# A change to a kernel

A Trainium2 kernel in raw Bass. Each change is traced through the code before it is run; then its result is given, and at the end why.

## The inputs

The reference program's inputs, by name, type and shape:

~~~text
x: float32 [625, 256]
src: int32 [20625]
dst: int32 [20625]
edge_weight: float32 [20625]
L0_gnn_W1: float32 [256, 256]
L0_gnn_b1: float32 [256]
L0_gnn_g1: float32 [256]
L0_gnn_be1: float32 [256]
L0_gnn_W2: float32 [256, 256]
L0_gnn_b2: float32 [256]
L0_gnn_g2: float32 [256]
L0_gnn_be2: float32 [256]
L0_gnn_eps: float32 [1]
L0_mix_Wqkv: float32 [768, 256]
L0_mix_bqkv: float32 [768]
L0_mix_Wproj: float32 [256, 256]
L0_mix_bproj: float32 [256]
L0_mix_temperature: float32 [1, 8, 1, 1]
L0_ffn_gate_w: float32 [256, 8]
L0_ffn_gate_b: float32 [8]
L0_ffn_W1: float32 [8, 256, 512]
L0_ffn_b1: float32 [8, 512]
L0_ffn_W2: float32 [8, 512, 256]
L0_ffn_b2: float32 [8, 256]
~~~

## The kernel

This version passes the check below. Parts that the changes do not touch are left out, as marked.

~~~python
from contextlib import ExitStack
import concourse.bass as bass
from concourse import mybir
F32 = mybir.dt.float32
BF16 = mybir.dt.bfloat16
F16 = mybir.dt.float16
I32 = mybir.dt.int32
ALU = mybir.AluOpType
ACT = mybir.ActivationFunctionType
AX = mybir.AxisListType
RMAX = bass.bass_isa.ReduceOp.max
N = 625
H, D = 8, 32
D1 = D + 1
C = 256
NT, R = 5, 125
KC = C // 128
HALF = 313
NP = 2 * HALF
E = 20625
NX, HID = 8, 512
MC = HID // 128
LN_EPS = 1e-5
GROUP = 7
GROUPS = 3
TILES_REG = GROUP * GROUPS
REGIONS = H
TILES = TILES_REG * REGIONS
REAL_TILES = -(-E // 128)
STEP = 81
WIN = 18
BEFORE = 6
KEYS = WIN * NT
TILE_OFF = [(j * 128 * N) // E for j in range(TILES_REG)]
REG_NODES = TILE_OFF[-1] + WIN
REG_COLS = REG_NODES * NT
AW = STEP * (REGIONS - 1) + REG_NODES
COL = {n: i for i, n in enumerate(["gb1", "gb1_", "gg1", "gg1_", "gbe1", "gbe1_",
                                   "gb2", "gb2_", "gg2", "gg2_", "gbe2", "gbe2_"])}
COL_FB1 = 12
COLS = COL_FB1 + NX * MC
ROW_BQKV, ROW_BPROJ, ROW_GB, ROW_TEMP, ROW_EPS = 0, 768, 1024, 1032, 1040
ROWS = 1041
CST_ID, CST_IOTA, CST_KEY = 0, 128, 256
CST_RANK = CST_KEY + TILES
CST_DST = CST_RANK + NX
CSTS = CST_DST + N
SCALE2 = float(D) ** 0.5
SCALE = float(D) ** 0.25
SHIFT = SCALE2
REST = 2.0 * (float(D) - 0.5 * SCALE2 * SCALE2)
def graph_layer(nc, x, esrc, edst, ew, cst, cols, rows, wqkvT, wprojT, gw1, gw2, gatew, fw1, fw2, fb2, out):
    with ExitStack() as ctx:
        def sb(name, shape, dt=F32):
            return ctx.enter_context(nc.sbuf_tensor(name, shape, dt))
        def sem(name):
            return ctx.enter_context(nc.semaphore(name))
        ps = ctx.enter_context(nc.psum_tensor("ps", [128, 8, 512], F32))
        ps16 = ps[:, :, :].bitcast(F16)
        TS = R + 1
        x_sb = sb("x_sb", [R, NT, C])
        cst_sb = sb("cst_sb", [128, CSTS])
        cols_sb = sb("cols_sb", [128, COLS])
# ... lines 64 to 70 left out
        gw2_sb = sb("gw2_sb", [128, KC, C])
        gatew_sb = sb("gatew_sb", [128, KC, NX])
        fb2_sb = sb("fb2_sb", [NX, C])
        fw1_sb = sb("fw1_sb", [128, 2, KC, HID])
        fw2_sb = sb("fw2_sb", [128, 2, MC, C])
        ident = cst_sb[:, CST_ID:CST_ID + 128]
        iota = cst_sb[:, CST_IOTA:CST_IOTA + 128]
        ident16 = sb("ident16", [128, 128], F16)
# ... lines 79 to 86 left out
        ones = sb("ones", [128, 32])
        rest_c = sb("rest_c", [128, R])
        zeros = sb("zeros", [128, 512], BF16)
# ... lines 90 to 97 left out
        any_p = sb("any_p", [128, 1])
        any_all = sb("any_all", [128, 1])
        flag = sb("flag", [128, 1], I32)
        oh_src = sb("oh_src", [128, GROUPS, GROUP, R])
        oh_key = sb("oh_key", [128, GROUPS, GROUP, KEYS])
        oh_dst = sb("oh_dst", [128, GROUPS, GROUP, KEYS])
        A = sb("A", [R, NT, AW])
        full_dst = oh_key[:, 0:1].rearrange("p g q k -> p (g q k)")
        full_src = sb("full_src", [128, R])
        in_chunk = sb("in_chunk", [128, TILES])
        qk = sb("qk", [R, NT, 2 * C])
        v1 = sb("v1", [R, NT, H, D1])
        ss = sb("ss", [R, NT, 2 * H])
        nrm = sb("nrm", [R, NT, 2 * H])
        qT = sb("qT", [128, H, NP], F16)
        kT = sb("kT", [128, H, NP], F16)
        work = sb("work", [128, 2 * NT * NP])
        sq = work[0:R, 0:NT * 2 * C].rearrange("p (t c) -> p t c", t=NT)
        split = work[0:R, 0:NT * 4 * C].bitcast(F16).rearrange("p (t a h s d) -> p t a h s d", t=NT, a=2, h=H, s=4)
        P = work[0:R, :].rearrange("p (s k n) -> p s k n", s=2, k=NT)
        act_h = work[:, 0:2 * MC * NP].rearrange("p (s m n) -> p s m n", s=2, m=MC)
        temp = sb("temp", [128, 2])
        vrest = sb("vrest", [R, H * D1])
        ysum = sb("ysum", [R, 2, NT, D1])
# ... lines 122 to 134 left out
        acc = sb("acc", [R, NT, C])
        x2n = y
        x2T = xnT
        prob = sb("prob", [R, NT, NX])
        red = sb("red", [R, NT])
        rank1 = sb("rank1", [R, NT, NX])
        top1 = sb("top1", [R, NT, NX])
        rest = sb("rest", [R, NT, NX])
        top2 = sb("top2", [R, NT, NX])
        cw = sb("cw", [R, NT, NX])
        cwe = sb("cwe", [R, NX, NT])
        cwT = sb("cwT", [NX, N])
        cst_in, rows_in, cols_in, edges_in = (sem(n) for n in ("cst_in", "rows_in", "cols_in", "edges_in"))
        x_in = [sem(f"x_in{t}") for t in range(NT)]
        wqkv_in, wsmall_in = sem("wqkv_in"), sem("wsmall_in")
        fw_in = [sem("fw_in0"), sem("fw_in1")]
        out_done = sem("out_done")
        consts_set = sem("consts_set")
        dve_step = sem("dve_step")
        ln_var, ln_std, xn_ready = sem("ln_var"), sem("ln_std"), sem("xn_ready")
# ... lines 155 to 164 left out
        adj_zeroed, adj_ready, chunk_set = sem("adj_zeroed"), sem("adj_ready"), sem("chunk_set")
        scores_ready, squares_ready, pv_done, head_step, y_ready, yT_ps, yT_ready = (
            sem(n) for n in ("scores_ready", "squares_ready", "pv_done", "head_step", "y_ready", "yT_ps", "yT_ready"))
# ... lines 168 to 172 left out
        x2n_ready, x2T_ps, x2T_ready = sem("x2n_ready"), sem("x2T_ps"), sem("x2T_ready")
        gate_ps, logits_ready, exp_ready, cw_ready = sem("gate_ps"), sem("logits_ready"), sem("exp_ready"), sem("cw_ready")
        cwT_ps, cwT_ready, bias_ps = sem("cwT_ps"), sem("cwT_ready"), sem("bias_ps")
        up_ps, gelu_ready, down_ps, down_added = sem("up_ps"), sem("gelu_ready"), sem("down_ps"), sem("down_added")
        MIX = (2, 3, 6, 7, 2)
        block = ctx.enter_context(nc.Block())
        @block.sync
        def _(sp):
            for t in range(NT):
                sp.dma_start(x_sb[:, t, :], x[t * R:(t + 1) * R, :]).then_inc(x_in[t], 16)
            sp.dma_start(src_i[:, :], esrc[:, :]).then_inc(edges_in, 16)
            sp.dma_start(dst_i[:, :], edst[:, :]).then_inc(edges_in, 16)
            sp.dma_start(w_sb[:, :], ew[:, :]).then_inc(edges_in, 16)
            sp.dma_start(wqkv_sb[:, :, :], wqkvT.rearrange("(k p) n -> p k n", p=128)).then_inc(wqkv_in, 16)
            sp.dma_start(cols_sb[:, :], cols[:, :]).then_inc(cols_in, 16)
            for dst, src in ((wproj_sb, wprojT), (gw1_sb, gw1), (gw2_sb, gw2), (gatew_sb, gatew)):
                sp.dma_start(dst[:, :, :], src.rearrange("(k p) n -> p k n", p=128)).then_inc(wsmall_in, 16)
            sp.dma_start(fb2_sb[:, :], fb2[:, :]).then_inc(wsmall_in, 16)
            for s in range(2):
                sp.dma_start(fw1_sb[:, s], fw1[s].rearrange("(k p) n -> p k n", p=128)).then_inc(fw_in[s], 16)
                sp.dma_start(fw2_sb[:, s], fw2[s].rearrange("(k p) n -> p k n", p=128)).then_inc(fw_in[s], 16)
            with sp.Fori(0, NX // 2 - 1) as i:
                for s in range(2):
                    sp.wait_ge(down_ps, (i * 2 + s + 1) * NT)
                    w1 = fw1[bass.ds(i * 2 + 2 + s, 1)].rearrange("e (k p) n -> p (e k) n", p=128)
                    w2 = fw2[bass.ds(i * 2 + 2 + s, 1)].rearrange("e (k p) n -> p (e k) n", p=128)
                    sp.dma_start(fw1_sb[:, s], w1).then_inc(fw_in[s], 16)
                    sp.dma_start(fw2_sb[:, s], w2).then_inc(fw_in[s], 16)
            for t in range(NT):
                sp.wait_ge(down_added, NX * NT + t + 1)
                sp.dma_start(out[t * R:(t + 1) * R, :], acc[:, t, :]).then_inc(out_done, 16)
            sp.wait_ge(out_done, 16 * NT)
        @block.gpsimd
        def _(pool):
            nc.gpsimd.memset(A[:, :, :], 0.0).then_inc(adj_zeroed, 1)
            for t in range(NT):
                pool.wait_ge(lo_ready, t + 1)
                nc.gpsimd.tensor_copy(split[:, t, 0, :, 2, :], split[:, t, 0, :, 1, :])
                nc.gpsimd.tensor_copy(split[:, t, 1, :, 3, :], split[:, t, 1, :, 1, :]).then_inc(split_ready, 1)
            pool.wait_ge(edges_in, 48)
            with pool.Fori(0, H // 2) as i:
                for n in range(2 * GROUPS):
                    g = n % GROUPS
                    pool.wait_ge(key_ready, i * (2 * GROUPS) + (n + 1))
                    pool.wait_ge(group_free, i * (2 * GROUPS) + (n + 1))
                    wt = w_sb[:, bass.ds(i * (2 * TILES_REG) + n * GROUP, GROUP)]
                    nc.gpsimd.tensor_tensor(oh_dst[:, g], oh_key[:, g], wt.unsqueeze(2).to_broadcast([128, GROUP, KEYS]),
                                            ALU.mult).then_inc(dst_ready, 1)
            pool.wait_ge(any_ready, 1)
            nc.gpsimd.partition_all_reduce(any_all[:, :], any_p[:, :], 128, RMAX).then_inc(flag_max, 1)
        @block.scalar
        def _(act):
            act.dma_start(cst_sb[:, :], cst[:, :]).then_inc(cst_in, 16)
            act.dma_start(rows_sb[:, :], rows.partition_broadcast(128)).then_inc(rows_in, 16)
            act.wait_ge(consts_set, 8)
            act.wait_ge(ln_var, 1)
            nc.scalar.activation(std[0:R, :], mv[0:R, :, 1], ACT.Sqrt, bias=eps_c[0:R, :]).then_inc(ln_std, 1)
            for t in range(NT):
                act.wait_ge(xT_ps, t + 1)
                nc.scalar.copy(xnT[:, :, t * R:(t + 1) * R],
                               ps[:, 2 + t % 2, 0:KC * R].rearrange("p (m r) -> p m r", m=KC)).then_inc(xT_ready, 1)
            for t in range(NT):
                act.wait_ge(qkv_ready, t + 1)
                nc.scalar.activation(sq[:, t, :], qk[:, t, :], ACT.Square).then_inc(sq_ready, 1)
            act.wait_ge(ss_ready, 1)
            nc.scalar.activation(nrm[:, :, 0:H], ss[:, :, 0:H], ACT.Sqrt, scale=SCALE2).then_inc(nrm_ready, 1)
            nc.scalar.activation(nrm[:, :, H:2 * H], ss[:, :, H:2 * H], ACT.Sqrt).then_inc(nrm_ready, 1)
            for t in range(NT):
                act.wait_ge(qk_normed, t + 1)
                for a in range(2):
                    nc.scalar.copy(split[:, t, a, :, 0::3 - a, :][:, :, 0:2],
                                   qk[:, t, a * C:(a + 1) * C].rearrange("p (h d) -> p h d", d=D)
                                   .unsqueeze(2).to_broadcast([R, H, 2, D])).then_inc(hi_ready, 1)
            for t in range(NT):
                act.wait_ge(qkT_ps, t + 1)
                for a, buf in ((0, qT), (1, kT)):
                    bank = ps16[:, 2 * (t % 2) + a, 0:H * TS].rearrange("p (h r) -> p h r", h=H)
                    nc.scalar.copy(buf[:, :, t * R:(t + 1) * R], bank[:, :, 0:R]).then_inc(qkT_ready, 1)
            act.wait_ge(rows_in, 16)
            with act.Fori(0, H // 2) as i:
                for s in range(2):
                    nc.scalar.copy(temp[0:R, s:s + 1],
                                   rows_sb[0:R, bass.ds(i * 2 + (ROW_TEMP + s), 1)]).then_inc(temp_ready, 1)
                    act.wait_ge(temp_ready, i * 2 + (s + 1))
                    act.wait_ge(pv_done, i * 2 + (s + 1))
# ... lines 258 to 263 left out
            def y_out():
                for t in range(NT):
                    act.wait_ge(yT_ps, t + 1)
                    nc.scalar.copy(yT[:, :, t * R:(t + 1) * R],
                                   ps[:, 2 + t % 2, 0:KC * R].rearrange("p (m r) -> p m r", m=KC)).then_inc(yT_ready, 1)
            def linear_out(layer):
                for m in range(KC):
                    act.wait_ge(lin_ps, layer * KC + m + 1)
                    if layer == 1 and m == 0:
                        act.wait_ge(bn_ready, 1)
                    b = cols_sb[:, (COL["gb1"] if layer == 0 else COL["gb2"]) + m:][:, 0:1]
                    nc.scalar.activation(hT[:, m, :].rearrange("p (a n) -> p a n", a=2), ps[:, 4 * m:4 * m + 2, 0:HALF],
                                         ACT.Identity, bias=b).then_inc(lin_ready, 1)
            def bn_std(layer):
                act.wait_ge(bvar_ready, layer + 1)
                nc.scalar.activation(bstd[:, :], bmv[:, :, 1], ACT.Sqrt, bias=eps_c[:, :]).then_inc(bstd_ready, 1)
            act.wait_ge(cols_in, 16)
            y_out()
            linear_out(0)
            bn_std(0)
            linear_out(1)
            bn_std(1)
            act.wait_ge(ln_var, 2)
            nc.scalar.activation(std[0:R, :], mv[0:R, :, 1], ACT.Sqrt, bias=eps_c[0:R, :]).then_inc(ln_std, 1)
            for t in range(NT):
                act.wait_ge(x2T_ps, t + 1)
                nc.scalar.copy(x2T[:, :, t * R:(t + 1) * R],
                               ps[:, t % 2, 0:KC * R].rearrange("p (m r) -> p m r", m=KC)).then_inc(x2T_ready, 1)
            act.wait_ge(logits_ready, 1)
            nc.scalar.activation(prob[:, :, :], prob[:, :, :], ACT.Exp).then_inc(exp_ready, 1)
            with act.Fori(0, NX // 2) as i:
                for s in range(2):
                    for m in range(MC):
                        g = s * MC + m
                        act.wait_ge(up_ps, i * (2 * MC) + g + 1)
                        b = cols_sb[:, bass.ds(i * (2 * MC) + (COL_FB1 + g), 1)]
                        nc.scalar.activation(act_h[:, s, m, :].rearrange("p (a n) -> p a n", a=2),
                                             ps[:, 2 * (m % 2):2 * (m % 2) + 2, 0:HALF],
                                             ACT.Gelu, bias=b).then_inc(gelu_ready, 1)
        @block.vector
        def _(dve):
            steps = [0]
            def then(ins):
                steps[0] += 1
                ins.then_inc(dve_step, 1)
                dve.wait_ge(dve_step, steps[0])
            nc.vector.memset(eps_c[:, :], LN_EPS).then_inc(consts_set, 1)
            nc.vector.memset(zeros[:, :], 0.0).then_inc(consts_set, 1)
            nc.vector.memset(shift_c[:, :], SHIFT).then_inc(consts_set, 1)
            nc.vector.memset(ones[:, :], 1.0).then_inc(consts_set, 1)
            nc.vector.memset(rest_c[:, :], REST).then_inc(consts_set, 1)
            for buf in (xnT, qT):
                nc.vector.memset(buf[:, :, N:NP], 0.0).then_inc(consts_set, 1)
            nc.vector.memset(v1[:, :, :, D:D1].rearrange("p t h o -> p t (h o)"), 1.0).then_inc(consts_set, 1)
            dve.wait_ge(consts_set, 8)
            def row_norm(src, dst, ready, layer):
                for t in range(NT):
# ... lines 321 to 329 left out
                for t in range(NT):
                    nc.vector.tensor_scalar(dst[:, t, :], src[:, t, :], mv[0:R, t, 0:1], rstd[0:R, t:t + 1],
                                            ALU.subtract, ALU.mult).then_inc(ready, 1)
            row_norm(x_sb, xn, xn_ready, 0)
            dve.wait_ge(edges_in, 48)
            dve.wait_ge(cst_in, 16)
            nc.vector.tensor_copy(ident16[:, :], ident)
            nc.vector.tensor_copy(srcf[:, :], src_i[:, :])
            then(nc.vector.tensor_copy(dstf[:, :], dst_i[:, :]))
            then(nc.vector.tensor_scalar(chunk[:, :], srcf[:, :], float(R), None, ALU.is_ge))
            for c in range(2, NT):
# ... lines 341 to 348 left out
            nc.vector.tensor_tensor(w_out[:, :], out_win[:, :], w_sb[:, :], ALU.mult)
            nc.vector.reduce_max(any_p[:, :], out_win[:, 0:REAL_TILES], AX.X).then_inc(any_ready, 1)
            dve.wait_ge(rows_in, 16)
            for t in range(NT):
# ... lines 353 to 355 left out
                nc.vector.tensor_tensor(v1[:, t, :, 0:D],
                                        ps[0:R, 5 + 2 * (t % 2), 0:256].rearrange("p (h d) -> p h d", d=D),
                                        rows_sb[0:R, ROW_BQKV + 512:ROW_BQKV + 768].rearrange("p (h d) -> p h d", d=D),
                                        ALU.add).then_inc(qkv_ready, 1)
            for t in range(NT):
                dve.wait_ge(sq_ready, t + 1)
# ... lines 362 to 380 left out
            def add_region(i, r):
                dve.wait_ge(region_ps, i * 2 + (r + 1))
                dve.wait_ge(region_added, i * 2 + (r + 2))
                span = A[:, :, bass.ds(i * (2 * STEP) + r * STEP, REG_NODES)]
                nc.vector.tensor_tensor(span, span, ps[0:R, r, 0:REG_COLS].rearrange("p (d c) -> p c d", c=NT),
                                        ALU.add).then_inc(region_added, 1)
# ... lines 387 to 445 left out
            def aggregate():
                for m in range(KC):
                    dve.wait_ge(agg_ps, m + 1)
                    nc.vector.scalar_tensor_tensor(gT[:, m, :].rearrange("p (a n) -> p a n", a=2),
                                                   xnT[:, m, :].rearrange("p (a n) -> p a n", a=2), eps1[:, :],
                                                   ps[:, 4 * m:4 * m + 2, 0:HALF], ALU.mult, ALU.add).then_inc(agg_ready, 1)
# ... lines 452 to 476 left out
            for t in range(NT):
                dve.wait_ge(mix_ps, t + 1)
                nc.vector.tensor_tensor(acc[:, t, :], acc[:, t, :], ps[0:R, MIX[t], 0:C],
                                        ALU.add).then_inc(mix_added, 1)
            dve.wait_ge(mix_added, NT)
            row_norm(acc, x2n, x2n_ready, 1)
# ... lines 483 to 486 left out
            def per_row(op_out, a, b, op):
                then(nc.vector.tensor_tensor(op_out, a, b[:, :].unsqueeze(2).to_broadcast([R, NT, NX]), op))
# ... lines 489 to 496 left out
            def first_max(src, dst):
                then(nc.vector.tensor_reduce(red[:, :], src[:, :, :], AX.X, ALU.max))
                per_row(rank1[:, :, :], src[:, :, :], red, ALU.is_equal)
                then(nc.vector.tensor_tensor(rank1[:, :, :], rank1[:, :, :], rank, ALU.mult))
                then(nc.vector.tensor_reduce(red[:, :], rank1[:, :, :], AX.X, ALU.max))
                per_row(dst[:, :, :], rank1[:, :, :], red, ALU.is_equal)
            first_max(prob, top1)
            then(nc.vector.scalar_tensor_tensor(rest[:, :, :], top1[:, :, :], -2.0, prob[:, :, :], ALU.mult, ALU.add))
            first_max(rest, top2)
            then(nc.vector.tensor_tensor(top1[:, :, :], top1[:, :, :], top2[:, :, :], ALU.add))
            then(nc.vector.tensor_tensor(cw[:, :, :], top1[:, :, :], prob[:, :, :], ALU.mult))
            nc.vector.tensor_copy(cwe[:, :, :], cw[:, :, :].rearrange("p t e -> p e t")).then_inc(cw_ready, 1)
            dve.wait_ge(cwT_ps, 1)
            nc.vector.tensor_copy(cwT[:, 0:4 * R], ps[0:NX, 7, 0:4 * R])
            nc.vector.tensor_copy(cwT[:, 4 * R:N], ps[0:NX, 6, 0:R]).then_inc(cwT_ready, 1)
            for t in range(NT):
                dve.wait_ge(bias_ps, t + 1)
                nc.vector.tensor_tensor(acc[:, t, :], acc[:, t, :],
                                        ps[0:R, 4 + t % 4, 0:C], ALU.add).then_inc(down_added, 1)
            with dve.Fori(0, NX // 2) as i:
                for s in range(2):
                    for t in range(NT):
                        dve.wait_ge(down_ps, i * (2 * NT) + (s * NT + t + 1))
                        wcol = cwe[:, :, :].rearrange("p e t -> p (e t)")[:, bass.ds(i * (2 * NT) + (s * NT + t), 1)]
                        nc.vector.scalar_tensor_tensor(acc[:, t, :], ps[0:R, 4 + t % 4, 0:C],
                                                       wcol, acc[:, t, :], ALU.mult, ALU.add).then_inc(down_added, 1)
        @block.tensor
        def _(pe):
            pe.sem_inc(group_free, GROUPS)
            pe.sem_inc(region_added, 2)
            pe.sem_inc(squares_ready, 2)
            pe.sem_inc(pv_done, 2)
            pe.sem_inc(gelu_ready, 2)
            pe.wait_ge(cst_in, 16)
            pe.wait_ge(consts_set, 8)
            for t in range(NT):
                pe.wait_ge(xn_ready, t + 1)
# ... lines 534 to 567 left out
            def scores(i, s, kt):
                u = s * NT + kt
                pe.wait_ge(squares_ready, i * (2 * NT) + (u + 1))
                head = i * 2 + s
                for a in range(2):
                    last = nc.tensor.matmul(ps[0:R, 2 + 2 * (u % 2) + a, 0:HALF],
                                            kT_flat[:, bass.ds(head * NP + kt * R, R)],
                                            qT_flat[:, bass.ds(head * NP + a * HALF, HALF)], start=True, stop=True)
                last.then_inc(scores_ready, 1)
# ... lines 577 to 585 left out
            def weigh(i, s):
                pe.wait_ge(squares_ready, i * (2 * NT) + ((s + 1) * NT + 2))
                for qt in range(NT):
                    for kt in range(NT):
                        last = nc.tensor.matmul(ps[0:R, 6 + s, qt * D1:(qt + 1) * D1], P[:, s, kt, qt * R:(qt + 1) * R],
                                                v1_flat[:, bass.ds(kt * (H * D1) + (i * 2 + s) * D1, D1)],
                                                start=(kt == 0), stop=(kt == NT - 1))
                last.then_inc(pv_done, 1)
# ... lines 594 to 652 left out
            def mix_attention(t):
                for k in range(KC):
                    nc.tensor.matmul(ps[0:R, MIX[t], 0:C], yT[:, k, t * R:(t + 1) * R], wproj_sb[:, k, :],
                                     start=(k == 0), stop=False, skip_group_check=True)
            def mix_gin(t):
                for m in range(KC):
                    last = nc.tensor.matmul(ps[0:R, MIX[t], m * 128:(m + 1) * 128], gT[:, m, t * R:(t + 1) * R], ident,
                                            start=False, stop=(m == KC - 1), skip_group_check=True)
                last.then_inc(mix_ps, 1)
# ... lines 662 to 687 left out
            for t in range(NT):
                pe.wait_ge(x2n_ready, t + 1)
                if t >= 2:
                    pe.wait_ge(x2T_ready, t - 1)
# ... lines 692 to 698 left out
                    last = nc.tensor.matmul(ps[0:R, 7, t * NX:(t + 1) * NX], x2T[:, k, t * R:(t + 1) * R],
                                            gatew_sb[:, k, :], start=(k == 0), stop=(k == KC - 1))
            last.then_inc(gate_ps, 1)
            pe.wait_ge(cw_ready, 1)
            for t in range(NT):
                o = ps[0:NX, 7, t * R:(t + 1) * R] if t < 4 else ps[0:NX, 6, 0:R]
                last = nc.tensor.transpose(o, cw[:, t, :], ident[0:R, 0:R])
            last.then_inc(cwT_ps, 1)
            pe.wait_ge(cwT_ready, 1)
            for t in range(NT):
                if t == 4:
                    pe.wait_ge(down_added, 1)
                nc.tensor.matmul(ps[0:R, 4 + t % 4, 0:C], cwT[:, t * R:(t + 1) * R],
                                 fb2_sb[:, :], start=True, stop=True).then_inc(bias_ps, 1)
            with pe.Fori(0, NX // 2) as i:
                for s in range(2):
                    pe.wait_ge(fw_in[s], i * 32 + 32)
                    for m in range(MC):
                        g = s * MC + m
                        pe.wait_ge(gelu_ready, i * (2 * MC) + (g + 1))
                        for k in range(KC):
                            for a in range(2):
                                last = nc.tensor.matmul(ps[:, 2 * (m % 2) + a, 0:HALF],
                                                        fw1_sb[:, s, k, m * 128:(m + 1) * 128],
                                                        x2T[:, k, a * HALF:(a + 1) * HALF],
                                                        start=(k == 0), stop=(k == KC - 1))
                        last.then_inc(up_ps, 1)
                    pe.wait_ge(gelu_ready, i * (2 * MC) + ((s + 1) * MC + 2))
                    for t in range(NT):
                        if t == 0 or t == 4:
                            pe.wait_ge(down_added, i * (2 * NT) + (s * NT + NT + t // 4))
                        for k in range(MC):
                            last = nc.tensor.matmul(ps[0:R, 4 + t % 4, 0:C],
                                                    act_h[:, s, k, t * R:(t + 1) * R], fw2_sb[:, s, k, :],
                                                    start=(k == 0), stop=(k == MC - 1))
                        last.then_inc(down_ps, 1)
def kernel(**inputs):
    import numpy as np
    import concourse.bacc as bacc
    from concourse.bass_utils import run_bass_kernel_spmd
    a = {k: np.asarray(v) for k, v in inputs.items()}
    f32 = np.float32
    def edge_tiles(v, fill):
        pad = np.full(TILES * 128, fill, v.dtype)
        pad[:E] = v
        return np.ascontiguousarray(pad.reshape(TILES, 128).T)
    cst = np.zeros((128, CSTS), f32)
    cst[:, CST_ID:CST_ID + 128] = np.eye(128, dtype=f32)
    cst[:, CST_IOTA:CST_IOTA + 128] = np.arange(128, dtype=f32)
    first = [STEP * (t // TILES_REG) + TILE_OFF[t % TILES_REG] for t in range(TILES)]
    cst[:, CST_KEY:CST_KEY + TILES] = np.array([NT * (BEFORE - f) for f in first], f32)
    cst[:, CST_RANK:CST_RANK + NX] = np.arange(NX, 0, -1, dtype=f32)
    cst[:, CST_DST:CST_DST + N] = np.arange(N, dtype=f32)
    def by_partition(v):
        return v.reshape(-1, 128).T
    cols = np.concatenate([by_partition(a["L0_gnn_" + k]) for k in ("b1", "g1", "be1", "b2", "g2", "be2")]
                          + [by_partition(a["L0_ffn_b1"].reshape(-1))], axis=1)
    rows = np.concatenate([a["L0_mix_bqkv"], a["L0_mix_bproj"], a["L0_ffn_gate_b"],
                           a["L0_mix_temperature"].reshape(-1), a["L0_gnn_eps"]])
    arrays = {
        "x": a["x"], "esrc": edge_tiles(a["src"], 0), "edst": edge_tiles(a["dst"], N - 1),
        "ew": edge_tiles(a["edge_weight"], 0), "cst": cst, "cols": cols, "rows": rows,
        "wqkvT": a["L0_mix_Wqkv"].T, "wprojT": a["L0_mix_Wproj"].T, "gw1": a["L0_gnn_W1"], "gw2": a["L0_gnn_W2"],
        "gatew": a["L0_ffn_gate_w"], "fw1": a["L0_ffn_W1"], "fw2": a["L0_ffn_W2"], "fb2": a["L0_ffn_b2"],
    }
    arrays = {k + "_dram": np.ascontiguousarray(v) for k, v in arrays.items()}
    nc = bacc.Bacc("TRN2", target_bir_lowering=False, num_devices=1)
    args = [nc.dram_tensor(k, v.shape, mybir.dt.from_np(v.dtype), kind="ExternalInput").ap() for k, v in arrays.items()]
    out = nc.dram_tensor("out_dram", (N, C), F32, kind="ExternalOutput").ap()
    graph_layer(nc, *args, out)
    r = run_bass_kernel_spmd(nc, [arrays], core_ids=[0])
    return r.results[0]["out_dram"]
~~~

## The check

Each version is built for the chip and then run in the instruction-level simulator with its race detector on. The run must end, and the outputs must be finite and agree with the reference within bounds. A version can fail by a data race, a semaphore race, a deadlock, NaN or inf, wrong values, a read of memory that it has not written, or a refusal by the build. The simulator fills memory that was never written with NaN and refuses most reads of bytes that still belong to an earlier tile. The race detector takes semaphore waits and drains, with what follows from them, as order. Queue order serves between TensorE's matmuls and transposes, except in the row-tile case below; on another engine it does not order a compute instruction's write after an earlier compute instruction's read, whatever the distance. It also counts as data races, when nothing orders them, two engines on one PSUM bank and 32-partition quadrant, reads included; two matmuls from different row tiles of one tiling mode into one bank and quadrant; and two Pool instructions in which different Q7 cores both read or both write the same 16 partitions, the cores being counted from each operand's start partition. A wait on an engine's compute instruction covers its earlier compute instructions. Most reads of SBUF or PSUM bytes last written under another tensor's name are refused, padding included.

## Change 1, to the kernel above

~~~diff
--- before.py
+++ after.py
@@ -20,6 +20,10 @@
 E = 20625
 NX, HID = 8, 512
 MC = HID // 128
+XTILES = (2 * N - NX) // 128 + NX
+XTILES_MIN = -(-2 * N // 128)
+SCRATCH = XTILES + 2
+EXPERT = KC * HID + MC * C
 LN_EPS = 1e-5
 GROUP = 7
 GROUPS = 3
@@ -44,7 +48,11 @@
 CST_ID, CST_IOTA, CST_KEY = 0, 128, 256
 CST_RANK = CST_KEY + TILES
 CST_DST = CST_RANK + NX
-CSTS = CST_DST + N
+CST_TRI = CST_DST + N
+CST_THR = CST_TRI + 128
+CST_LT = CST_THR + NT
+CST_G = CST_LT + NX * NX
+CSTS = CST_G + XTILES
 SCALE2 = float(D) ** 0.5
 SCALE = float(D) ** 0.25
 SHIFT = SCALE2
@@ -71,8 +79,9 @@
         gw2_sb = sb("gw2_sb", [128, KC, C])
         gatew_sb = sb("gatew_sb", [128, KC, NX])
         fb2_sb = sb("fb2_sb", [NX, C])
-        fw1_sb = sb("fw1_sb", [128, 2, KC, HID])
-        fw2_sb = sb("fw2_sb", [128, 2, MC, C])
+        arena = sb("arena", [128, max(NX * EXPERT, 2 * EXPERT + 2 * NT * NP + TILES_REG * (R + 2 * KEYS))])
+        W_WORK = 2 * EXPERT
+        W_OH = W_WORK + 2 * NT * NP
         ident = cst_sb[:, CST_ID:CST_ID + 128]
         iota = cst_sb[:, CST_IOTA:CST_IOTA + 128]
         ident16 = sb("ident16", [128, 128], F16)
@@ -98,9 +107,10 @@
         any_p = sb("any_p", [128, 1])
         any_all = sb("any_all", [128, 1])
         flag = sb("flag", [128, 1], I32)
-        oh_src = sb("oh_src", [128, GROUPS, GROUP, R])
-        oh_key = sb("oh_key", [128, GROUPS, GROUP, KEYS])
-        oh_dst = sb("oh_dst", [128, GROUPS, GROUP, KEYS])
+        ohs = arena[:, W_OH:W_OH + TILES_REG * (R + 2 * KEYS)]
+        oh_src = ohs[:, 0:TILES_REG * R].rearrange("p (g q r) -> p g q r", g=GROUPS, q=GROUP)
+        oh_key = ohs[:, TILES_REG * R:TILES_REG * (R + KEYS)].rearrange("p (g q k) -> p g q k", g=GROUPS, q=GROUP)
+        oh_dst = ohs[:, TILES_REG * (R + KEYS):].rearrange("p (g q k) -> p g q k", g=GROUPS, q=GROUP)
         A = sb("A", [R, NT, AW])
         full_dst = oh_key[:, 0:1].rearrange("p g q k -> p (g q k)")
         full_src = sb("full_src", [128, R])
@@ -111,11 +121,10 @@
         nrm = sb("nrm", [R, NT, 2 * H])
         qT = sb("qT", [128, H, NP], F16)
         kT = sb("kT", [128, H, NP], F16)
-        work = sb("work", [128, 2 * NT * NP])
+        work = arena[:, W_WORK:W_OH]
         sq = work[0:R, 0:NT * 2 * C].rearrange("p (t c) -> p t c", t=NT)
         split = work[0:R, 0:NT * 4 * C].bitcast(F16).rearrange("p (t a h s d) -> p t a h s d", t=NT, a=2, h=H, s=4)
         P = work[0:R, :].rearrange("p (s k n) -> p s k n", s=2, k=NT)
-        act_h = work[:, 0:2 * MC * NP].rearrange("p (s m n) -> p s m n", s=2, m=MC)
         temp = sb("temp", [128, 2])
         vrest = sb("vrest", [R, H * D1])
         ysum = sb("ysum", [R, 2, NT, D1])
@@ -138,17 +147,40 @@
         prob = sb("prob", [R, NT, NX])
         red = sb("red", [R, NT])
         rank1 = sb("rank1", [R, NT, NX])
-        top1 = sb("top1", [R, NT, NX])
+        tops = sb("tops", [R, 2, NT, NX])
+        top1, top2 = tops[:, 0], tops[:, 1]
         rest = sb("rest", [R, NT, NX])
-        top2 = sb("top2", [R, NT, NX])
         cw = sb("cw", [R, NT, NX])
-        cwe = sb("cwe", [R, NX, NT])
+        pair = sb("pair", [R, 2, NT, NX])
+        wtop = sb("wtop", [R, 2, NT])
+        sel = sb("sel", [R, NT, NX], BF16)
+        tri = sb("tri", [128, 128], BF16)
+        ones16 = sb("ones16", [128, 128], BF16)
+        tiles_gt = sb("tiles_gt", [R, NX, NT])
+        tiles_e = sb("tiles_e", [R, NX])
+        before = sb("before", [R, NX, NX])
+        base_e = sb("base_e", [R, NX])
+        slot_e = sb("slot_e", [R, NT, NX])
+        slot_f = sb("slot_f", [R, 2, NT])
+        slot_i = sb("slot_i", [R, 2, NT], I32)
+        end_e = sb("end_e", [R, NX])
+        past = sb("past", [R, XTILES, NX])
+        meta = sb("meta", [R, XTILES + 1])
+        meta_i = sb("meta_i", [R, XTILES + 1], I32)
+        x_rows = sb("x_rows", [128, C])
+        xT_t = sb("xT_t", [128, KC, 128])
+        h_rows = sb("h_rows", [128, HID])
+        hT_t = sb("hT_t", [128, MC, 128])
+        y_rows = sb("y_rows", [128, C])
+        got = qk[:, :, :].rearrange("p t (j c) -> p t j c", j=2)
         cwT = sb("cwT", [NX, N])
         cst_in, rows_in, cols_in, edges_in = (sem(n) for n in ("cst_in", "rows_in", "cols_in", "edges_in"))
         x_in = [sem(f"x_in{t}") for t in range(NT)]
         wqkv_in, wsmall_in = sem("wqkv_in"), sem("wsmall_in")
-        fw_in = [sem("fw_in0"), sem("fw_in1")]
-        out_done = sem("out_done")
+        fw_in = sem("fw_in")
+        scratch_zeroed, scattered, tile_in, y_written, out_done = (
+            sem(n) for n in ("scratch_zeroed", "scattered", "tile_in", "y_written", "out_done"))
+        gathered = [sem(f"gathered{t}") for t in range(NT)]
         consts_set = sem("consts_set")
         dve_step = sem("dve_step")
         ln_var, ln_std, xn_ready = sem("ln_var"), sem("ln_std"), sem("xn_ready")
@@ -173,7 +205,13 @@
         x2n_ready, x2T_ps, x2T_ready = sem("x2n_ready"), sem("x2T_ps"), sem("x2T_ready")
         gate_ps, logits_ready, exp_ready, cw_ready = sem("gate_ps"), sem("logits_ready"), sem("exp_ready"), sem("cw_ready")
         cwT_ps, cwT_ready, bias_ps = sem("cwT_ps"), sem("cwT_ready"), sem("bias_ps")
-        up_ps, gelu_ready, down_ps, down_added = sem("up_ps"), sem("gelu_ready"), sem("down_ps"), sem("down_added")
+        sel_ready, rank_ps, slots_ready, meta_ready, bias_added = (
+            sem(n) for n in ("sel_ready", "rank_ps", "slots_ready", "meta_ready", "bias_added"))
+        x_turned, xT_copied, up_ps, up_copied, h_turned, gelu_ready, down_ps, y_copied, tile_added = (
+            sem(n) for n in ("x_turned", "xT_copied", "up_ps", "up_copied", "h_turned", "gelu_ready", "down_ps",
+                             "y_copied", "tile_added"))
+        x_slots = nc.dram_tensor("x_slots", (SCRATCH * 128, C), F32, kind="Internal").ap()
+        y_slots = nc.dram_tensor("y_slots", (XTILES * 128, C), F32, kind="Internal").ap()
         MIX = (2, 3, 6, 7, 2)
         block = ctx.enter_context(nc.Block())
         @block.sync
@@ -188,20 +226,39 @@
             for dst, src in ((wproj_sb, wprojT), (gw1_sb, gw1), (gw2_sb, gw2), (gatew_sb, gatew)):
                 sp.dma_start(dst[:, :, :], src.rearrange("(k p) n -> p k n", p=128)).then_inc(wsmall_in, 16)
             sp.dma_start(fb2_sb[:, :], fb2[:, :]).then_inc(wsmall_in, 16)
-            for s in range(2):
-                sp.dma_start(fw1_sb[:, s], fw1[s].rearrange("(k p) n -> p k n", p=128)).then_inc(fw_in[s], 16)
-                sp.dma_start(fw2_sb[:, s], fw2[s].rearrange("(k p) n -> p k n", p=128)).then_inc(fw_in[s], 16)
-            with sp.Fori(0, NX // 2 - 1) as i:
-                for s in range(2):
-                    sp.wait_ge(down_ps, (i * 2 + s + 1) * NT)
-                    w1 = fw1[bass.ds(i * 2 + 2 + s, 1)].rearrange("e (k p) n -> p (e k) n", p=128)
-                    w2 = fw2[bass.ds(i * 2 + 2 + s, 1)].rearrange("e (k p) n -> p (e k) n", p=128)
-                    sp.dma_start(fw1_sb[:, s], w1).then_inc(fw_in[s], 16)
-                    sp.dma_start(fw2_sb[:, s], w2).then_inc(fw_in[s], 16)
-            for t in range(NT):
-                sp.wait_ge(down_added, NX * NT + t + 1)
+            def expert(e):
+                sp.dma_start(arena[:, e * EXPERT:e * EXPERT + KC * HID].rearrange("p (k n) -> p k n", k=KC),
+                             fw1[e].rearrange("(k p) n -> p k n", p=128)).then_inc(fw_in, 16)
+                sp.dma_start(arena[:, e * EXPERT + KC * HID:(e + 1) * EXPERT].rearrange("p (k n) -> p k n", k=MC),
+                             fw2[e].rearrange("(k p) n -> p k n", p=128)).then_inc(fw_in, 16)
+            expert(0)
+            expert(1)
+            sp.wait_ge(adj_ready, 1)
+            sp.wait_ge(pv_done, H + 2)
+            for e in range(2, NX):
+                expert(e)
+            sp.wait_ge(scattered, 16 * 2 * NT)
+            sp.wait_ge(meta_ready, 1)
+            n_tiles = sp.value_load(meta_i[0:1, XTILES:XTILES + 1], min_val=XTILES_MIN, max_val=XTILES)
+            def load(g, before_it):
+                if before_it is not None:
+                    sp.wait_ge(x_turned, before_it)
+                sp.dma_start(x_rows[:, :], x_slots[bass.ds(g * 128, 128), :]).then_inc(tile_in, 16)
+            def store(g):
+                sp.wait_ge(y_copied, g + 1)
+                sp.dma_start(y_slots[bass.ds(g * 128, 128), :], y_rows[:, :]).then_inc(y_written, 16)
+            load(0, None)
+            load(1, 1)
+            load(2, 2)
+            with sp.Fori(0, n_tiles - 1) as g:
+                load(g + 3, g + 3)
+                store(g)
+            store(n_tiles - 1)
+            for t in range(NT):
+                sp.wait_ge(tile_added, t + 1)
                 sp.dma_start(out[t * R:(t + 1) * R, :], acc[:, t, :]).then_inc(out_done, 16)
             sp.wait_ge(out_done, 16 * NT)
+            sp.wait_ge(tile_in, n_tiles * 16 + 32)
         @block.gpsimd
         def _(pool):
             nc.gpsimd.memset(A[:, :, :], 0.0).then_inc(adj_zeroed, 1)
@@ -220,10 +277,29 @@
                                             ALU.mult).then_inc(dst_ready, 1)
             pool.wait_ge(any_ready, 1)
             nc.gpsimd.partition_all_reduce(any_all[:, :], any_p[:, :], 128, RMAX).then_inc(flag_max, 1)
+            pool.wait_ge(slots_ready, 1)
+            pool.wait_ge(x2n_ready, NT)
+            pool.wait_ge(scratch_zeroed, 16)
+            for t in range(NT):
+                for j in range(2):
+                    nc.gpsimd.indirect_dma_start(
+                        out=x_slots[:, :], out_offset=bass.IndirectOffsetOnAxis(ap=slot_i[:, j, t:t + 1], axis=0),
+                        in_=x2n[:, t, :], in_offset=None).then_inc(scattered, 16)
+            pool.wait_ge(meta_ready, 1)
+            n_tiles = pool.value_load(meta_i[0:1, XTILES:XTILES + 1], min_val=XTILES_MIN, max_val=XTILES)
+            pool.wait_ge(y_written, n_tiles * 16 + 16)
+            for t in range(NT):
+                for j in range(2):
+                    nc.gpsimd.indirect_dma_start(
+                        out=got[:, t, j, :], out_offset=None, in_=y_slots[:, :],
+                        in_offset=bass.IndirectOffsetOnAxis(ap=slot_i[:, j, t:t + 1], axis=0)).then_inc(gathered[t], 16)
         @block.scalar
         def _(act):
             act.dma_start(cst_sb[:, :], cst[:, :]).then_inc(cst_in, 16)
             act.dma_start(rows_sb[:, :], rows.partition_broadcast(128)).then_inc(rows_in, 16)
+            act.wait_ge(consts_set, 8)
+            act.dma_start(x_slots.rearrange("(g p) c -> p g c", p=128),
+                          zeros[:, :].bitcast(F32).unsqueeze(1).to_broadcast([128, SCRATCH, C])).then_inc(scratch_zeroed, 16)
             act.wait_ge(consts_set, 8)
             act.wait_ge(ln_var, 1)
             nc.scalar.activation(std[0:R, :], mv[0:R, :, 1], ACT.Sqrt, bias=eps_c[0:R, :]).then_inc(ln_std, 1)
@@ -291,15 +367,24 @@
                                ps[:, t % 2, 0:KC * R].rearrange("p (m r) -> p m r", m=KC)).then_inc(x2T_ready, 1)
             act.wait_ge(logits_ready, 1)
             nc.scalar.activation(prob[:, :, :], prob[:, :, :], ACT.Exp).then_inc(exp_ready, 1)
-            with act.Fori(0, NX // 2) as i:
-                for s in range(2):
-                    for m in range(MC):
-                        g = s * MC + m
-                        act.wait_ge(up_ps, i * (2 * MC) + g + 1)
-                        b = cols_sb[:, bass.ds(i * (2 * MC) + (COL_FB1 + g), 1)]
-                        nc.scalar.activation(act_h[:, s, m, :].rearrange("p (a n) -> p a n", a=2),
-                                             ps[:, 2 * (m % 2):2 * (m % 2) + 2, 0:HALF],
-                                             ACT.Gelu, bias=b).then_inc(gelu_ready, 1)
+            act.wait_ge(meta_ready, 1)
+            n_tiles = act.value_load(meta_i[0:1, XTILES:XTILES + 1], min_val=XTILES_MIN, max_val=XTILES)
+            def copy_xT(g):
+                act.wait_ge(x_turned, g + 1)
+                nc.scalar.copy(xT_t[:, :, :], ps[:, 2, 0:KC * 128].rearrange("p (m r) -> p m r", m=KC)).then_inc(xT_copied, 1)
+            def gelu(g):
+                e = act.value_load(meta_i[0:1, bass.ds(g, 1)], min_val=0, max_val=NX - 1)
+                act.wait_ge(h_turned, g + 1)
+                for m in range(MC):
+                    b = cols_sb[:, bass.ds(e * MC + (COL_FB1 + m), 1)]
+                    nc.scalar.activation(hT_t[:, m, :], ps[:, 1, m * 128:(m + 1) * 128], ACT.Gelu,
+                                         bias=b).then_inc(gelu_ready, 1)
+            copy_xT(0)
+            copy_xT(1)
+            with act.Fori(0, n_tiles - 1) as g:
+                gelu(g)
+                copy_xT(g + 2)
+            gelu(n_tiles - 1)
         @block.vector
         def _(dve):
             steps = [0]
@@ -334,6 +419,8 @@
             dve.wait_ge(edges_in, 48)
             dve.wait_ge(cst_in, 16)
             nc.vector.tensor_copy(ident16[:, :], ident)
+            nc.vector.tensor_copy(tri[:, :], cst_sb[:, CST_TRI:CST_TRI + 128])
+            nc.vector.memset(ones16[:, :], 1.0)
             nc.vector.tensor_copy(srcf[:, :], src_i[:, :])
             then(nc.vector.tensor_copy(dstf[:, :], dst_i[:, :]))
             then(nc.vector.tensor_scalar(chunk[:, :], srcf[:, :], float(R), None, ALU.is_ge))
@@ -503,30 +590,77 @@
             first_max(prob, top1)
             then(nc.vector.scalar_tensor_tensor(rest[:, :, :], top1[:, :, :], -2.0, prob[:, :, :], ALU.mult, ALU.add))
             first_max(rest, top2)
-            then(nc.vector.tensor_tensor(top1[:, :, :], top1[:, :, :], top2[:, :, :], ALU.add))
-            then(nc.vector.tensor_tensor(cw[:, :, :], top1[:, :, :], prob[:, :, :], ALU.mult))
-            nc.vector.tensor_copy(cwe[:, :, :], cw[:, :, :].rearrange("p t e -> p e t")).then_inc(cw_ready, 1)
+            nc.vector.tensor_tensor(sel[:, :, :], top1, top2, ALU.add).then_inc(sel_ready, 1)
+            then(nc.vector.tensor_tensor(pair[:, :, :, :].rearrange("p j t e -> p j (t e)"),
+                                         tops[:, :, :, :].rearrange("p j t e -> p j (t e)"),
+                                         prob[:, :, :].rearrange("p t e -> p (t e)").unsqueeze(1)
+                                         .to_broadcast([R, 2, NT * NX]), ALU.mult))
+            nc.vector.tensor_tensor(cw[:, :, :], pair[:, 0], pair[:, 1], ALU.add).then_inc(cw_ready, 1)
+            then(nc.vector.tensor_reduce(wtop[:, :, :], pair[:, :, :, :], AX.X, ALU.add))
+            dve.wait_ge(rank_ps, 1)
+            then(nc.vector.tensor_tensor(tiles_gt[:, :, :],
+                                         ps[0:R, 5, NT * NX:(NT + 1) * NX].unsqueeze(2).to_broadcast([R, NX, NT]),
+                                         cst_sb[0:R, CST_THR:CST_THR + NT].unsqueeze(1).to_broadcast([R, NX, NT]),
+                                         ALU.is_gt))
+            then(nc.vector.tensor_reduce(tiles_e[:, :], tiles_gt[:, :, :], AX.X, ALU.add))
+            then(nc.vector.tensor_tensor(before[:, :, :], tiles_e[:, :].unsqueeze(1).to_broadcast([R, NX, NX]),
+                                         cst_sb[0:R, CST_LT:CST_LT + NX * NX].rearrange("p (a b) -> p a b", a=NX),
+                                         ALU.mult))
+            then(nc.vector.tensor_reduce(base_e[:, :], before[:, :, :], AX.X, ALU.add))
+            then(nc.vector.scalar_tensor_tensor(slot_e[:, :, :], base_e[:, :].unsqueeze(1).to_broadcast([R, NT, NX]),
+                                                128.0, ps[0:R, 5, 0:NT * NX].rearrange("p (t e) -> p t e", t=NT),
+                                                ALU.mult, ALU.add))
+            then(nc.vector.tensor_tensor(pair[:, :, :, :].rearrange("p j t e -> p j (t e)"),
+                                         tops[:, :, :, :].rearrange("p j t e -> p j (t e)"),
+                                         slot_e[:, :, :].rearrange("p t e -> p (t e)").unsqueeze(1)
+                                         .to_broadcast([R, 2, NT * NX]), ALU.mult))
+            then(nc.vector.tensor_reduce(slot_f[:, :, :], pair[:, :, :, :], AX.X, ALU.add))
+            nc.vector.tensor_copy(slot_i[:, :, :], slot_f[:, :, :]).then_inc(slots_ready, 1)
+            then(nc.vector.tensor_tensor(end_e[:, :], base_e[:, :], tiles_e[:, :], ALU.add))
+            then(nc.vector.tensor_tensor(past[:, :, :],
+                                         cst_sb[0:R, CST_G:CST_G + XTILES].unsqueeze(2).to_broadcast([R, XTILES, NX]),
+                                         end_e[:, :].unsqueeze(1).to_broadcast([R, XTILES, NX]), ALU.is_ge))
+            nc.vector.tensor_reduce(meta[:, 0:XTILES], past[:, :, :], AX.X, ALU.add)
+            then(nc.vector.tensor_copy(meta[:, XTILES:XTILES + 1], end_e[:, NX - 1:NX]))
+            nc.vector.tensor_copy(meta_i[:, :], meta[:, :]).then_inc(meta_ready, 1)
             dve.wait_ge(cwT_ps, 1)
             nc.vector.tensor_copy(cwT[:, 0:4 * R], ps[0:NX, 7, 0:4 * R])
             nc.vector.tensor_copy(cwT[:, 4 * R:N], ps[0:NX, 6, 0:R]).then_inc(cwT_ready, 1)
             for t in range(NT):
                 dve.wait_ge(bias_ps, t + 1)
-                nc.vector.tensor_tensor(acc[:, t, :], acc[:, t, :],
-                                        ps[0:R, 4 + t % 4, 0:C], ALU.add).then_inc(down_added, 1)
-            with dve.Fori(0, NX // 2) as i:
-                for s in range(2):
-                    for t in range(NT):
-                        dve.wait_ge(down_ps, i * (2 * NT) + (s * NT + t + 1))
-                        wcol = cwe[:, :, :].rearrange("p e t -> p (e t)")[:, bass.ds(i * (2 * NT) + (s * NT + t), 1)]
-                        nc.vector.scalar_tensor_tensor(acc[:, t, :], ps[0:R, 4 + t % 4, 0:C],
-                                                       wcol, acc[:, t, :], ALU.mult, ALU.add).then_inc(down_added, 1)
+                nc.vector.tensor_tensor(acc[:, t, :], acc[:, t, :], ps[0:R, 4 + t % 4, 0:C],
+                                        ALU.add).then_inc(bias_added, 1)
+            dve.wait_ge(meta_ready, 1)
+            n_tiles = dve.value_load(meta_i[0:1, XTILES:XTILES + 1], min_val=XTILES_MIN, max_val=XTILES)
+            def copy_up(g):
+                dve.wait_ge(up_ps, g + 1)
+                nc.vector.tensor_copy(h_rows[:, :], ps[:, 0, 0:HID]).then_inc(up_copied, 1)
+            def copy_y(g):
+                dve.wait_ge(down_ps, g + 1)
+                dve.wait_ge(y_written, g * 16 + 16)
+                nc.vector.tensor_copy(y_rows[:, :], ps[:, 3, 0:C]).then_inc(y_copied, 1)
+            copy_up(0)
+            copy_up(1)
+            copy_y(0)
+            with dve.Fori(1, n_tiles - 1) as g:
+                copy_up(g + 1)
+                copy_y(g)
+            copy_y(n_tiles - 1)
+            for t in range(NT):
+                dve.wait_ge(gathered[t], 32)
+                if t == 0:
+                    dve.wait_ge(bias_added, NT)
+                then(nc.vector.scalar_tensor_tensor(acc[:, t, :], got[:, t, 0, :], wtop[:, 0, t:t + 1], acc[:, t, :],
+                                                    ALU.mult, ALU.add))
+                nc.vector.scalar_tensor_tensor(acc[:, t, :], got[:, t, 1, :], wtop[:, 1, t:t + 1], acc[:, t, :],
+                                               ALU.mult, ALU.add).then_inc(tile_added, 1)
         @block.tensor
         def _(pe):
             pe.sem_inc(group_free, GROUPS)
             pe.sem_inc(region_added, 2)
             pe.sem_inc(squares_ready, 2)
             pe.sem_inc(pv_done, 2)
-            pe.sem_inc(gelu_ready, 2)
+            pe.sem_inc(y_written, 16)
             pe.wait_ge(cst_in, 16)
             pe.wait_ge(consts_set, 8)
             for t in range(NT):
@@ -699,6 +833,14 @@
                     last = nc.tensor.matmul(ps[0:R, 7, t * NX:(t + 1) * NX], x2T[:, k, t * R:(t + 1) * R],
                                             gatew_sb[:, k, :], start=(k == 0), stop=(k == KC - 1))
             last.then_inc(gate_ps, 1)
+            pe.wait_ge(sel_ready, 1)
+            nc.tensor.matmul(ps[0:R, 5, 0:NT * NX], tri[0:R, 0:R], sel[:, :, :].rearrange("p t e -> p (t e)"),
+                             start=True, stop=False, skip_group_check=True)
+            for t in range(NT):
+                last = nc.tensor.matmul(ps[0:R, 5, (t + 1) * NX:(NT + 1) * NX].rearrange("p (t e) -> p t e", e=NX),
+                                        ones16[0:R, 0:R], sel[:, t:t + 1, :].to_broadcast([R, NT - t, NX]),
+                                        start=False, stop=(t == NT - 1), skip_group_check=True)
+            last.then_inc(rank_ps, 1)
             pe.wait_ge(cw_ready, 1)
             for t in range(NT):
                 o = ps[0:NX, 7, t * R:(t + 1) * R] if t < 4 else ps[0:NX, 6, 0:R]
@@ -707,31 +849,48 @@
             pe.wait_ge(cwT_ready, 1)
             for t in range(NT):
                 if t == 4:
-                    pe.wait_ge(down_added, 1)
+                    pe.wait_ge(bias_added, 1)
                 nc.tensor.matmul(ps[0:R, 4 + t % 4, 0:C], cwT[:, t * R:(t + 1) * R],
                                  fb2_sb[:, :], start=True, stop=True).then_inc(bias_ps, 1)
-            with pe.Fori(0, NX // 2) as i:
-                for s in range(2):
-                    pe.wait_ge(fw_in[s], i * 32 + 32)
-                    for m in range(MC):
-                        g = s * MC + m
-                        pe.wait_ge(gelu_ready, i * (2 * MC) + (g + 1))
-                        for k in range(KC):
-                            for a in range(2):
-                                last = nc.tensor.matmul(ps[:, 2 * (m % 2) + a, 0:HALF],
-                                                        fw1_sb[:, s, k, m * 128:(m + 1) * 128],
-                                                        x2T[:, k, a * HALF:(a + 1) * HALF],
-                                                        start=(k == 0), stop=(k == KC - 1))
-                        last.then_inc(up_ps, 1)
-                    pe.wait_ge(gelu_ready, i * (2 * MC) + ((s + 1) * MC + 2))
-                    for t in range(NT):
-                        if t == 0 or t == 4:
-                            pe.wait_ge(down_added, i * (2 * NT) + (s * NT + NT + t // 4))
-                        for k in range(MC):
-                            last = nc.tensor.matmul(ps[0:R, 4 + t % 4, 0:C],
-                                                    act_h[:, s, k, t * R:(t + 1) * R], fw2_sb[:, s, k, :],
-                                                    start=(k == 0), stop=(k == MC - 1))
-                        last.then_inc(down_ps, 1)
+            pe.wait_ge(meta_ready, 1)
+            n_tiles = pe.value_load(meta_i[0:1, XTILES:XTILES + 1], min_val=XTILES_MIN, max_val=XTILES)
+            pe.wait_ge(fw_in, 32 * NX)
+            def expert_of(g):
+                return pe.value_load(meta_i[0:1, bass.ds(g, 1)], min_val=0, max_val=NX - 1)
+            def turn_x(g):
+                pe.wait_ge(tile_in, g * 16 + 16)
+                for k in range(KC):
+                    last = nc.tensor.transpose(ps[:, 2, k * 128:(k + 1) * 128], x_rows[:, k * 128:(k + 1) * 128], ident)
+                last.then_inc(x_turned, 1)
+            def up(g, e):
+                pe.wait_ge(xT_copied, g + 1)
+                for k in range(KC):
+                    last = nc.tensor.matmul(ps[:, 0, 0:HID], xT_t[:, k, :],
+                                            arena[:, bass.ds(e * EXPERT + k * HID, HID)],
+                                            start=(k == 0), stop=(k == KC - 1))
+                last.then_inc(up_ps, 1)
+            def turn_h(g):
+                pe.wait_ge(up_copied, g + 1)
+                for m in range(MC):
+                    last = nc.tensor.transpose(ps[:, 1, m * 128:(m + 1) * 128], h_rows[:, m * 128:(m + 1) * 128], ident)
+                last.then_inc(h_turned, 1)
+            def down(g, e):
+                pe.wait_ge(gelu_ready, (g + 1) * MC)
+                for m in range(MC):
+                    last = nc.tensor.matmul(ps[:, 3, 0:C], hT_t[:, m, :],
+                                            arena[:, bass.ds(e * EXPERT + (KC * HID + m * C), C)],
+                                            start=(m == 0), stop=(m == MC - 1))
+                last.then_inc(down_ps, 1)
+            turn_x(0)
+            up(0, expert_of(0))
+            turn_x(1)
+            with pe.Fori(0, n_tiles - 1) as g:
+                turn_h(g)
+                up(g + 1, expert_of(g + 1))
+                turn_x(g + 2)
+                down(g, expert_of(g))
+            turn_h(n_tiles - 1)
+            down(n_tiles - 1, expert_of(n_tiles - 1))
 def kernel(**inputs):
     import numpy as np
     import concourse.bacc as bacc
@@ -749,6 +908,10 @@
     cst[:, CST_KEY:CST_KEY + TILES] = np.array([NT * (BEFORE - f) for f in first], f32)
     cst[:, CST_RANK:CST_RANK + NX] = np.arange(NX, 0, -1, dtype=f32)
     cst[:, CST_DST:CST_DST + N] = np.arange(N, dtype=f32)
+    cst[:, CST_TRI:CST_TRI + 128] = np.triu(np.ones((128, 128), f32), 1)
+    cst[:, CST_THR:CST_THR + NT] = 128 * np.arange(NT, dtype=f32)
+    cst[:, CST_LT:CST_LT + NX * NX] = np.tril(np.ones((NX, NX), f32), -1).reshape(-1)
+    cst[:, CST_G:CST_G + XTILES] = np.arange(XTILES, dtype=f32)
     def by_partition(v):
         return v.reshape(-1, 128).T
     cols = np.concatenate([by_partition(a["L0_gnn_" + k]) for k in ("b1", "g1", "be1", "b2", "g2", "be2")]
~~~

### Trace

1. The hunks, in order.
- Constants: XTILES = 1242//128 + 8 = 17, XTILES_MIN = 10, SCRATCH = 19, EXPERT = 2·512 + 4·256 = 2048. `cst` gains TRI, THR, LT and G columns.
- `fw1_sb`, `fw2_sb`, `oh_*` and `work` become views of one `arena`; `act_h` goes.
- New routing buffers, single-buffered `x_rows`, `xT_t`, `h_rows`, `hT_t`, `y_rows`, and `got` over `qk`.
- New semaphores, and DRAM scratch `x_slots` and `y_slots`.
- Sync: eight expert loads, tile loads, stores, output.
- Pool: scatter and gather. Scalar: scratch zeroing, `copy_xT`, `gelu`.
- Vector: slots, meta, `copy_up`, `copy_y`, final combine.
- Tensor: rank matmuls in bank 5; the tile pipeline in bank 2 (x turned), 0 (up), 1 (h turned), 3 (down).
- Host: the constants filled.

2. Arena size. 4096 + 6260 + 21·(125 + 180) = 4096 + 6260 + 6405 = 16761 words, above NX·EXPERT = 16384. That is 67044 bytes. The removed tensors held 8192 + 8192 + 25620 + 25040 = 67044 bytes, so this is neutral. The other new tensors add roughly 11 KB per partition; the total cannot be formed because allocations are left out.

3. Do experts 2 to 7 overwrite live bytes? They cover words 4096 to 16383, over `work` and much of the one-hots. Sync waits `pv_done >= H + 2`: the PE seeds 2 and each head adds 1, so 10 means that all eight heads finished reading P. `adj_ready` guards the one-hots, but its increment lies in left-out lines, so no finding rests on it. All views bear the name `arena`, so no foreign-name read arises. `pe.wait_ge(fw_in, 32 * NX)` waits for 256, which is all 16 DMAs at full count.

4. Rank matmuls. The first has start=True on columns 0..39 of bank 5, which clears the bits of the bank in the written quadrants. For t=0, `ones16` writes columns 8..47 with start=False: 8..39 accumulate, 40..47 have clear bits and are overwritten. For t=4 only 40..47 are written. Column group t therefore holds its strict in-tile prefix (`triu(…, 1)` gives p < r) plus all earlier tiles, and 40..47 the totals. This agrees with the PSUM page of the Trainium skill: without first_mm, a clear bit means overwrite and a set bit means add. Operands are bf16 zeros and ones, with fp32 sums, so counts are exact.

5. Slots and meta. `tiles_gt` compares each total with 0, 128, .., 512, giving ceil(count/128); no expert can exceed 625. `base_e` is the strict prefix, and slot = 128·base + rank. `meta[g]` counts experts whose end is at or before g, which is the expert of tile g, at most 7 for g < n_tiles. The total is `end_e[7]`, between 10 and 17. `pair` is rewritten after `cw` read it: the `wtop` reduction between them is wrapped in `then`, whose wait also covers the earlier `cw` instruction. Each instruction has one PSUM input.

6. Scratch. The zero DMA follows `consts_set` 8, and `zeros` as F32 is 256 wide, equal to C. Scatters wait `scratch_zeroed` 16, `slots_ready` and `x2n_ready`. Sync waits `scattered` 160, the full count of ten DMAs. Tiles up to n_tiles+1 are loaded: for 17 that is index 18, inside SCRATCH = 19.

7. Tile counts. Sync loads 0, 1, 2, then g+3 for g = 0..n-2, so n+2 loads; `tile_in` ends at 16n+32, as the final wait says. `turn_x` runs 0, 1, then g+2 up to n, so n+1 times; the last `load` waits `x_turned >= n+1`. `up` and `copy_up` each run n times. `copy_y` runs for 0, 1..n-2, n-1. No count falls short, and each consumer's producer is earlier in its queue, so no cycle appears. Load g+1 is issued only after `turn_x(g)`, which waited for the full count of load g, so increments of two loads never mix.

8. Reuse of SBUF buffers.
- `xT_t`: `copy_xT(g+2)` waits `x_turned` g+3, issued after `up(g+1)` on the PE.
- `h_rows`: `copy_up(g+1)` waits `up_ps` g+2, and `up(g+1)` comes after `turn_h(g)`.
- `hT_t`: `gelu(g+1)` waits `h_turned` g+2, and `turn_h(g+1)` comes after `down(g)`.
- `y_rows`: `copy_y(g)` waits `y_written >= g * 16 + 16`. With the PE's seed of 16, that is store g-1 complete.

9. Reuse of PSUM banks 0, 1, 2. `up(g+1)` follows `turn_h(g)`, whose wait `up_copied >= g+1` says that bank 0 was read. `turn_h(g)` follows `down(g-1)`, which waited `gelu_ready >= g*MC`, closing bank 1. `turn_x(g+2)` follows `up(g+1)`, which waited `xT_copied >= g+2`, closing bank 2.

10. Does anything make `down(g)` wait until `copy_y(g-1)` has read bank 3? Take g=1. `copy_y(0)` reads `ps[:, 3, 0:C]`. The DVE order is copy_up(0), copy_up(1), copy_y(0), copy_up(2), copy_y(1). The PE waits between `down(0)` and `down(1)` are:
- `turn_h(1)`: `up_copied >= 2`, which is copy_up(1), one place before copy_y(0).
- `up(2)`: `xT_copied >= 3`, which is ACT's copy_xT(2), after gelu(0) and `x_turned` 3; no DVE read of bank 3 behind it.
- `turn_x(3)`: `tile_in >= 64`, which is load(3). In Sync trip 0, `load(g + 3, g + 3)` stands before `store(g)`, so load(3) is issued before Sync waits `y_copied >= 1`.
- `down(1)`: `gelu_ready >= 8`, which is gelu(1), waiting on `h_turned` 2 from the PE itself.

None includes copy_y(0). The PE never waits on `y_copied`.

11. Middle and last trips. For g=5, turn_h(5) needs copy_up(5), just before copy_y(4). turn_x(7) needs load(7) of Sync trip 4, before store(4) and after store(3), which proves only copy_y(3). gelu(5) adds nothing. The epilogue `down(n-1)` follows `turn_h(n-1)`, covered by copy_up(n-1), again one place before copy_y(n-2). The lag is therefore exactly one read on every trip: the next PE trip would be ordered, this one is not. `down(g)` opens with start=True in bank 3 on all partitions, while the DVE may be reading the same bank and quadrants. The PSUM page of the Trainium skill calls for guarding by bank × quadrant and describes a TensorE write against a VectorE read as a collision.

12. Remaining places. Bias matmul t=1 overwrites bank 5 after `cwT_ready`, which stands behind the `slot_e` read in DVE order and its `then`. Bias t=4 waits `bias_added` 1. The gather waits `y_written >= 16n+16`, so all stores are in. The combine waits `gathered[t] >= 32`, both full DMAs, and `bias_added`; its two updates of `acc` are separated by `then`.

13. Weighing. Values, counts and bounds come out right on the printed lines, and no deadlock shows. The unordered pair `down(g)` write and `copy_y(g-1)` read on bank 3 exists by the semaphores alone, whatever the timing, from g=1 on. The forecast is a data race reported there. The residual doubt lies in the unformed space sum and the left-out lines.

Verdict before the run: it fails with a data race (chance of passing: 7 in 100).

### Result

The version failed with a data race.

~~~text
PsumBankConflict: PSUM bank conflict (core 0): PE WRITE(ps) and the earlier DVE READ(ps) both use PSUM bank 3, partitions 0-31, and nothing orders them: the earlier instruction is DVE instruction #248 and engine PE is only synchronized with DVE instructions through #247.
Prior Instruction I-1270 : DVE TensorCopy wait:S[y_written]>=16 out=[dt.float32@y_rows_set:[[256, 128], [1, 256]]] in=[dt.float32@ps_set+1536:[[4096, 128], [1, 256]]]  update:S[y_copied]++1
Current Instruction I-2142 :  PE Matmult out=[dt.float32@ps_set+1536:[[4096, 128], [1, 256]]] in=[dt.float32@arena_set:R[PE_tmp_2140][[16761, 128], [1, 256]], dt.float32@hT_t_set:[[512, 128], [1, 128]]] start_tensor_calc=True stop_tensor_calc=False tile_size=(128, 128) tile_position=(0, 0) 
~~~

## Trying a fix

Step 10 found this: the PE write is the first matmul of `down(1)` (start True, 1536 = bank 3), and DVE #248 is `copy_y(0)`, while PE holds DVE only through #247, `copy_up(1)`. A repair that keeps `down` in bank 3 alone must make `down(g)` wait for g reads; step 11's epilogue needs it too.

~~~diff
--- before.py
+++ after.py
@@ -877,4 +877,5 @@
             def down(g, e):
                 pe.wait_ge(gelu_ready, (g + 1) * MC)
+                pe.wait_ge(y_copied, g)
                 for m in range(MC):
                     last = nc.tensor.matmul(ps[:, 3, 0:C], hT_t[:, m, :],
~~~

`y_copied >= g` puts copy_y(0) to copy_y(g-1) before `down(g)`, in the loop and the epilogue; at g=0 it asks for nothing. No cycle appears: copy_y(g-1) needs `down(g-1)` and store(g-2), whose preceding load(g+1) needs only turn_x(g), issued earlier on the PE. The next increment, copy_y(g), follows `down(g)`, so the count cannot race. No space is added. The gathers and the final combine come after the reported point, so a hidden fault there is the main risk. Chance of passing: 85 in 100.

The patched version ran through, but was refused by a rule of the check.

~~~text
negative_wait: it waits on a semaphore against a negative constant, or a register that may be negative, for which a chip waits for ever: leave such a wait out: ['PE_tmp_2175']
~~~

### A second try, on top of the first

The first try cured the race: the run went through, and no second fault shows. What fell short is the form of its wait. The rule refuses a wait against a register that may be negative, and names `PE_tmp_2175`. The try put the bare `g` into `pe.wait_ge(y_copied, g)`. In the epilogue that is `n_tiles - 1`, and this register is likely the one named; the other epilogue waits ask for `g + 1` or a multiple of it, which comes to `n_tiles` again. A repair must keep the order after copy_y(g-1) with a count that is at least 1. A seed of 1 on `y_copied`, like the PE's seed of 16 on `y_written`, turns the PE's wait into `g + 1` and Sync's in `store` into `g + 2`. Waiting after `down(g)` instead would also order bank 3, but would hold `turn_h(g+1)` behind copy_y(g).

~~~diff
--- before.py
+++ after.py
@@ -246,5 +246,5 @@
                 sp.dma_start(x_rows[:, :], x_slots[bass.ds(g * 128, 128), :]).then_inc(tile_in, 16)
             def store(g):
-                sp.wait_ge(y_copied, g + 1)
+                sp.wait_ge(y_copied, g + 2)
                 sp.dma_start(y_slots[bass.ds(g * 128, 128), :], y_rows[:, :]).then_inc(y_written, 16)
             load(0, None)
@@ -662,4 +662,5 @@
             pe.sem_inc(pv_done, 2)
             pe.sem_inc(y_written, 16)
+            pe.sem_inc(y_copied, 1)
             pe.wait_ge(cst_in, 16)
             pe.wait_ge(consts_set, 8)
@@ -877,5 +878,5 @@
             def down(g, e):
                 pe.wait_ge(gelu_ready, (g + 1) * MC)
-                pe.wait_ge(y_copied, g)
+                pe.wait_ge(y_copied, g + 1)
                 for m in range(MC):
                     last = nc.tensor.matmul(ps[:, 3, 0:C], hT_t[:, m, :],
~~~

With the seed, `g + 1` is met once copies 0 to g-1 are done, and `g + 2` in `store(g)` once copies 0 to g are done, so both orders stay. The epilogue asks for `n_tiles` on the PE and `n_tiles + 1` on Sync; the final total is `n_tiles + 1`. The seed precedes every copy through the PE's own order. The earlier run went through, so the remaining risk is how the rule bounds these registers, and it is small. Chance of passing: 93 in 100.

The patched version passed the check.

The passing run confirms that the seed keeps both orders and satisfies the wait rule in the check; the patched version was not run on a chip. It cures the fault with no more order than bank 3 needs, and gives up no part of the change. As every `y_copied` wait changed at once, that the refused register was the epilogue's `n_tiles - 1` stays likely, not proven. The message refuses only a count that may be negative, so the second try's "at least 1" asked for more than the rule does. No other printed place needs mending.

## Why change 1 failed

Two engines on one PSUM bank and quadrant must be ordered by semaphores; the rule comes from the check and the PSUM page, by which an overlap on a chip raises `PSUM_COLLISION` and can corrupt the read. Before the change, `pe.wait_ge(down_added, ...)` at t == 0 and t == 4 protected the down banks; it went with its loop. The second rule: a wait's count must not possibly be negative, for a chip could then wait for ever.

The trace in hindsight. The forecast was right. Steps 10 and 11 decided it and hold; step 11's general lag recounts correctly: for g=5, load(7) proves only copy_y(3).

Step 5 is false in "Each instruction has one PSUM input": only the `tiles_gt` and `slot_e` instructions read PSUM there, one input each, and the rest read none.

The build reached simulation, which settles the space doubt in step 2; the message also confirms the arena width 16761. Step 3 left the `adj_ready` increment open, in left-out lines. The failing run stopped at bank 3; the patched version passed to the end, so the check finds no race there, nor in the gathers and the final combine.

To carry over. When a loop is rewritten as a cross-engine pipeline over single PSUM banks, check for each bank that the writer's waits reach the previous trip's read itself, not the reader engine's instruction just before it.
